# A change to a kernel

A Trainium2 kernel in raw Bass for eight cores. Each change is traced through the code before it is run; then its result is given, and at the end why.

## The inputs

From the reference program:

~~~python
kernel_name = 'mk_adaln_d1_jaxref_1024_f83685'
def setup_inputs(seed: int = 0):
    np.random.seed(seed)
    _w = jnp.asarray
    def _L0_attn_setup():
        import jax, jax.numpy as jnp
        import numpy as np
        B, S, D_IN = (4, 2048, 1024)
        D_Q = D_K = D_V = 1024
        key = jax.random.key(seed)
        ks = jax.random.split(key, 6)
        s = lambda d: 1.0 / np.sqrt(d)
        return {'x': jax.random.normal(ks[0], (B, S, D_IN), dtype=jnp.float32), 'Wk': jax.random.normal(ks[1], (D_K, D_IN), dtype=jnp.float32) * s(D_IN), 'Wq': jax.random.normal(ks[2], (D_Q, D_IN), dtype=jnp.float32) * s(D_IN), 'Wv': jax.random.normal(ks[3], (D_V, D_IN), dtype=jnp.float32) * s(D_IN), 'Wa': jax.random.normal(ks[4], (D_Q, D_K), dtype=jnp.float32) * s(D_K), 'Wb': jax.random.normal(ks[5], (D_V, D_V), dtype=jnp.float32) * s(D_V)}
    _L0_attn_in = _L0_attn_setup()
    def _L0_ffn_setup():
        import jax, jax.numpy as jnp
        import numpy as np
        BITS = 8
        LORA_RANK = 16
        LORA_ALPHA = 32
        SCALING = LORA_ALPHA / LORA_RANK
        def fake_quant_weight(w, bits=BITS):
            qmax = 2.0 ** (bits - 1) - 1
            scale = jnp.max(jnp.abs(w)) / qmax
            wq = jnp.clip(jnp.round(w / scale), -qmax - 1, qmax) * scale
            return w + jax.lax.stop_gradient(wq - w)
        def qat_lora_linear(x, W, b, A, B):
            Wq = fake_quant_weight(W)
            base = jnp.einsum('bsi,oi->bso', x, Wq) + b
            lora = jnp.einsum('bsr,or->bso', jnp.einsum('bsi,ri->bsr', x, A), B)
            return base + SCALING * lora
        key = jax.random.key(seed)
        ks = jax.random.split(key, 9)
        d, f = (1024, 4096)
        s_in = 1.0 / np.sqrt(d)
        s_ff = 1.0 / np.sqrt(f)
        return {'hidden_states': jax.random.normal(ks[0], (4, 2048, d), jnp.float32), 'W_fc': jax.random.normal(ks[1], (f, d), jnp.float32) * s_in, 'b_fc': jnp.zeros((f,), jnp.float32), 'A_fc': jax.random.normal(ks[2], (LORA_RANK, d), jnp.float32) * s_in, 'B_fc': jnp.zeros((f, LORA_RANK), jnp.float32), 'W_proj': jax.random.normal(ks[3], (d, f), jnp.float32) * s_ff, 'b_proj': jnp.zeros((d,), jnp.float32), 'A_proj': jax.random.normal(ks[4], (LORA_RANK, f), jnp.float32) * s_ff, 'B_proj': jnp.zeros((d, LORA_RANK), jnp.float32)}
    _L0_ffn_in = _L0_ffn_setup()
    _L0_c = _w((lambda *s: np.random.randn(*s).astype(np.float32) * 0.05)(4, 1024))
    _L0_wmod = _w((lambda *s: np.random.randn(*s).astype(np.float32) * 0.05)(1024, 6 * 1024) * (1024 ** -0.5))
    _d = {
        "L0_attn_x": _L0_attn_in["x"],
        "L0_attn_Wk": _L0_attn_in["Wk"],
        "L0_attn_Wq": _L0_attn_in["Wq"],
        "L0_attn_Wv": _L0_attn_in["Wv"],
        "L0_attn_Wa": _L0_attn_in["Wa"],
        "L0_attn_Wb": _L0_attn_in["Wb"],
        "L0_ffn_W_fc": _L0_ffn_in["W_fc"],
        "L0_ffn_b_fc": _L0_ffn_in["b_fc"],
        "L0_ffn_A_fc": _L0_ffn_in["A_fc"],
        "L0_ffn_B_fc": _L0_ffn_in["B_fc"],
        "L0_ffn_W_proj": _L0_ffn_in["W_proj"],
        "L0_ffn_b_proj": _L0_ffn_in["b_proj"],
        "L0_ffn_A_proj": _L0_ffn_in["A_proj"],
        "L0_ffn_B_proj": _L0_ffn_in["B_proj"],
        "L0_c": _L0_c,
        "L0_wmod": _L0_wmod,
    }
    _x0 = _d["L0_attn_x"]
    _d["L0_attn_x"] = jax.random.normal(jax.random.fold_in(jax.random.key(seed), 1), (4, 4096, 1024), dtype=_x0.dtype)
    del _x0
    return _d
~~~

## The kernel

This version passes the check below. Parts that the changes do not touch are left out, as marked.

~~~python
import numpy as np
import ml_dtypes
import concourse.bass as bass
import concourse.mybir as mybir
from concourse.bass_utils import run_bass_kernel_spmd
from concourse.alu_op_type import AluOpType as OP
from contextlib import ExitStack
F32 = mybir.dt.float32
BF16 = mybir.dt.bfloat16
AF = mybir.ActivationFunctionType
AX = mybir.AxisListType
S, OWN, D, FF, R = 4096, 2048, 1024, 4096, 16
NCH = 8
NQT = 16
NKT = 32
MAGIC = 12582912.0
SEG = ("sa", "ca", "ga", "sb", "cb", "gb")
SEG_COL = {"sa": 0, "ca": 1, "ga": 2, "sb": 3, "cb": 4, "gb": 5}
MACS = [8, 0, 8, 8, 8] + [0] * 11
AMAX_A = [0, 0, 3, 3, 3, 4, 4, 4, 4] + [0] * 7
AMAX_B = [0, 0, 2, 2, 2, 9, 8, 8, 8] + [0] * 7
QUANT_A = [0] * 10 + [5, 5, 5, 5, 5, 5]
QUANT_B = [0] * 9 + [6, 5, 5, 5, 5, 5, 3]
I_FIN = 9
N_EARLY = 6
NQO = 6
LOADS = []
FREED = []
SLOT = []
RING0 = (0, 1, 2, 3, 10, 11, 12, 13, 4, 5, 6, 7)
RING1 = (4, 5, 6, 7, 0, 1, 2, 3)
def _stage(kind, k, sem, count, slot):
    LOADS.append((kind, k))
    FREED.append((sem, count))
    SLOT.append(slot)
def _wm(k, slot):
    _stage("wm", k, "mac", k + 1, slot)
def _x(k, slot):
    _stage("x", k, "xnp" if k % 2 else "xn", k // 2 + 1, slot)
for _c in range(8):
    _stage("wa", _c, "wa", _c + 1, RING0[len(LOADS) % 12])
    _stage("wq", _c, "wq", _c + 1, RING0[len(LOADS) % 12])
for _c in range(8):
    _stage("wk", _c, "wk", _c + 1, RING0[len(LOADS) % 12])
for _k in range(4):
    _x(_k, RING0[len(LOADS) % 12])
for _k in range(16):
    _wm(_k, RING0[len(LOADS) % 12])
    if _k % 4 == 3:
        _x(4 + _k // 4, RING0[len(LOADS) % 12])
for _k in range(8, 32):
    _x(_k, RING1[len(LOADS) % 8])
N_X = len(LOADS)
for _k in range(8):
    _wm(16 + _k, len(LOADS) % 4)
for _c in range(8):
    _stage("wb", _c, "wb", _c + 1, len(LOADS) % 4)
for _c in range(8):
    _stage("wv", _c, "wv", _c + 1, len(LOADS) % 4)
N_START = len(LOADS)
RING = (0, 1, 2, 3, 8, 9)
_n = {"wm": 24, "am": 0, "qz": 0}
def _fill(kind, count):
    for _ in range(count):
        k = _n[kind]
        sem = {"wm": "mac", "am": "amx", "qz": "qz2"}[kind]
        _stage(kind, k, sem, k + 1, RING[(len(LOADS) - N_START) % 6])
        _n[kind] = k + 1
N_IT = []
for _i in range(NQT):
    _fill("am", AMAX_A[_i])
    _fill("qz", QUANT_A[_i])
    if _i >= 2:
        _fill("wm", MACS[_i])
    _fill("am", AMAX_B[_i])
    _fill("qz", QUANT_B[_i])
    if _i == NQT - 1:
        for _k in range(4):
            _stage("lo", _k, "lora", _k + 1, (8, 9, 2, 3)[_k])
    N_IT.append(len(LOADS))
PLACE = {what: n for n, what in enumerate(LOADS)}
BEFORE, USES = [], []
for _m in range(len(LOADS)):
    _same = [j for j in range(_m) if SLOT[j] == SLOT[_m]]
    BEFORE.append(_same[-1] if _same else None)
    USES.append(len(_same) + 1)
SEMS = (
    "ld0", "kset", "silu", "st0", "st1", "st2", "st3", "st4", "st5", "st6", "st7", "st8", "st9", "st10", "st11", "st12", "st13",
    "wa", "wq", "wk", "wv", "wb", "mac", "mpe", "mev", "gbst",
    "t2mm", "t2a", "mmm", "ma", "vmm", "vev",
    "bns", "lnv", "lstd", "rstd", "nmean", "xn", "xnp", "xtr", "kfe", "hown", "qmm", "qev",
    "qb0", "qb1", "qb2", "qb3", "ql0", "ql1",
    "sA", "sB", "mA", "nm", "expA", "expB", "corr", "resc", "linv",
    "trA", "trB", "tAe", "tBe", "pv", "ahv", "aht", "ahe", "op", "x1v", "ln2",
    "xr", "x1s0", "x1s1", "x1s2", "x1s3",
    "gmx", "amx", "amr", "amst", "amg", "fin", "lora", "qz1", "qz2",
    "qf0", "qf1", "qf2", "qf3", "qf4", "qf5", "qp0", "qp1", "qp2", "qp3", "qp4", "qp5",
    "std2", "rs2", "wf0", "wf1", "wf2", "wf3", "wf4", "wf5", "wf6", "wf7",
    "wp0", "wp1", "wp2", "wp3", "gbl", "gbs", "fx0", "fx1", "fxn", "ftr", "fh2",
    "l1mm", "l1e", "fc", "gelu", "l2mm", "l2e", "pj", "pjm", "rl0", "rl1", "radd",
    "outv", "outd0", "outd1",
)
def build():
    nc = bass.Bass("TRN2", target_bir_lowering=False, dynamic_dma_scratch_size=4096)
    def dram(name, shape, dt, kind):
        return nc.dram_tensor(name, shape, dt, kind=kind).ap()
    def din(name, shape, dt=F32):
        return dram(name, shape, dt, "ExternalInput")
    x_in = din("x_in", [S, D])
    ccol_in = din("ccol_in", [128, 8])
    wmod_in = din("wmod_in", [D, 6 * D])
    wk_in = din("wk_in", [D, D])
    wq_in = din("wq_in", [D, D])
    wv_in = din("wv_in", [8, 128, 1024])
    wa_in = din("wa_in", [D, D])
    wbT_in = din("wbT_in", [D, D])
    wfcT_in = din("wfcT_in", [D, FF])
    wpjT_in = din("wpjT_in", [FF, D])
    bfc_in = din("bfc_in", [128, 32])
    bpj_in = din("bpj_in", [1, D])
    lora_in = din("lora_in", [4, 128, 1024])
    idb_in = din("idb_in", [128, 128], BF16)
    out_hbm = dram("out", [OWN, D], F32, "ExternalOutput")
    x1_hbm = dram("x1_sc", [OWN, D], F32, "Internal")
    q_hbm = dram("q_sc", [NQT, 128, NCH, 128], BF16, "Internal")
    wfq_hbm = dram("wfq_sc", [D, FF], BF16, "Internal")
    wpq_hbm = dram("wpq_sc", [FF, D], BF16, "Internal")
    gb_hbm = dram("gb_sc", [1, D], F32, "Internal")
    am_hbm = dram("am_sc", [128, 2], F32, "Internal")
    es = ExitStack()
    def sb(name, cols, dt=F32):
        return es.enter_context(nc.sbuf_tensor(name, [128, cols], dt))
    KF = sb("KF", 32768, BF16)
    VT = sb("VT", 32768, BF16)
    R2 = sb("R2", 8192, BF16)
    R1 = sb("R1", 8192, BF16)
    R3 = sb("R3", 8192, BF16)
    ST = sb("ST", 4096)
    XR = sb("XR", 1024)
    MA = sb("MA", 2048)
    BC = sb("BC", 2304)
    QS = sb("QS", 2048, BF16)
    idb = sb("idb", 128, BF16)
    ones = sb("ones", 128)
    epsc = sb("epsc", 1)
    ccol = sb("ccol", 8)
    scol = sb("scol", 8)
    bfc = sb("bfc", 32)
    cols = {n: sb(n + "_col", 8) for n in ("sa", "ca", "sb", "cb")}
    bst = sb("bst", 24)
    mv = sb("mv", 64)
    std1 = sb("std1", 32)
    rstd1 = sb("rstd1", 32)
    nmr1 = sb("nmr1", 32)
    mv2 = sb("mv2", 32)
    std2 = sb("std2", 16)
    rstd2 = sb("rstd2", 16)
    mcol = sb("mcol", 16)
    lcol = sb("lcol", 16)
    amt = sb("amt", 64)
    amr = sb("amr", 2)
    amg = sb("amg", 2)
    inv = sb("inv", 2)
    inv2 = sb("inv2", 2)
    qsc = sb("qsc", 2)
    def stg(n):
        t = SLOT[n]
        if t < 4:
            return ST[:, t * 1024:(t + 1) * 1024]
        if t < 8:
            return R2[:, (t - 4) * 2048:(t - 3) * 2048].bitcast(F32)
        if t < 10:
            return R3[:, (t - 8) * 2048:(t - 7) * 2048].bitcast(F32)
        return VT[:, 8192 + (t - 10) * 2048:8192 + (t - 9) * 2048].bitcast(F32)
    wa_sb, wq_sb = VT[:, 16384:24576], VT[:, 24576:32768]
    wk_sb, t2_sb = KF[:, 16384:24576], KF[:, 24576:32768]
    wb_sb, wv_sb = R3[:], R1[:]
    m_sb, wvb = R1[:], R1[:]
    alphaA, alphaB, alphaT = R2[:, 0:2048], R2[:, 2048:4096], R2[:, 4096:8192]
    acc = [MA[:, 0:1024], MA[:, 1024:2048]]
    ga_bc = BC[:, 0:1024]
    amb = BC[:, 0:256]
    ah = BC[:, 1024:1536].bitcast(BF16)
    ahT = BC[:, 1536:2048].bitcast(BF16)
    qout = [MA[:, 0:512].bitcast(BF16), MA[:, 512:1024].bitcast(BF16)] + [
        R3[:, 4096 + j * 1024:4096 + (j + 1) * 1024] for j in range(4)]
    afc = BC[:, 0:512].bitcast(BF16)
    bfcB = BC[:, 512:1024].bitcast(BF16)
    apj = BC[:, 2048:2304].bitcast(BF16)
    bpjB = MA[:, 1024:1536].bitcast(BF16)
    l1 = MA[:, 1536:1792].bitcast(BF16)
    l2 = MA[:, 1792:2048].bitcast(BF16)
    hid_tiles = [R2, R1]
    gbs_bc, gbb_bc = ST[:, 2048:3072], ST[:, 3072:4096]
    res = [MA[:, 0:1024], XR[:]]
    tmp = BC[:, 1024:1536]
    def hid(oc):
        return hid_tiles[oc // 16][:, (oc % 16) * 512:(oc % 16 + 1) * 512]
    def q_bank(n):
        return n % 4 if n < 24 else 4 + n % 2
    def head_bank(t):
        return BTA if t == 14 else BTB
    def proj_bank(t):
        return 0 if t == 14 else BO
    def ff_bank(kt):
        return 2 + kt % 2 if kt < 4 else BTA + kt % 2
    def tokens_after(n):
        if n < 8:
            return 8 + n // 2 if n % 2 == 1 else None
        return n + 4 if n < 24 else None
    def qring(n):
        t = n % 8
        if t < 4:
            return BC[:, 1024 + t * 256:1024 + (t + 1) * 256].bitcast(BF16)
        return XR[:, (t - 4) * 256:(t - 3) * 256].bitcast(BF16)
    def h2(tb):
        return R3[:, (tb % 2) * 4096:(tb % 2 + 1) * 4096]
    def kf(half, ic, t0, n):
        o = half * 16384 + ic * 2048 + t0
        return KF[:, o:o + n]
    def kf_tile(kt):
        half, t0 = kt // 16, (kt % 16) * 128
        return KF[:, half * 16384:(half + 1) * 16384].rearrange(
            "p (i t) -> p i t", i=8)[:, :, t0:t0 + 128]
    PS = es.enter_context(nc.psum_tensor("PS", [128, 4096], F32))
    def bank(b):
        return PS[:, b * 512:(b + 1) * 512]
    def bankT(b):
        return PS[:, b * 512:(b + 1) * 512].bitcast(BF16)
    pE = PS[:, 0:2048]
    pO = PS[:, 2048:3072]
    BO, BTA, BTB = 4, 6, 7
    COL_BANK = {0: 4, 1: 5, 3: 7, 4: 7}
    sm = {n: es.enter_context(nc.semaphore("s_" + n)) for n in SEMS}
    def st_wait(e, n):
        e.wait_ge(sm["st%d" % SLOT[n]], 16 * USES[n])
    def seg_src(k):
        seg, kc = SEG[k // 8], k % 8
        c0 = SEG_COL[seg] * 1024
        return wmod_in[kc * 128:(kc + 1) * 128, c0:c0 + 1024]
    def w_src(k):
        if k < 32:
            ic, fq = k // 4, k % 4
            return wfcT_in[ic * 128:(ic + 1) * 128, fq * 1024:(fq + 1) * 1024]
        return wpjT_in[(k - 32) * 128:(k - 31) * 128, :]
    def w_dst(k):
        if k < 32:
            ic, fq = k // 4, k % 4
            return wfq_hbm[ic * 128:(ic + 1) * 128, fq * 1024:(fq + 1) * 1024]
        return wpq_hbm[(k - 32) * 128:(k - 31) * 128, :]
    def src_of(kind, k):
        if kind == "wm":
            return seg_src(k)
        if kind == "x":
            return x_in[k * 128:(k + 1) * 128, :]
        if kind in ("am", "qz"):
            return w_src(k)
        if kind == "lo":
            return lora_in[k]
        if kind == "wv":
            return wv_in[k]
        w = {"wa": wa_in, "wq": wq_in, "wk": wk_in, "wb": wbT_in}[kind]
        return w[k * 128:(k + 1) * 128, :]
    def qstore_sem(k):
        return "q%s%d" % ("f" if k < 32 else "p", k % NQO)
    def qstore_count(k):
        return sum(1 for j in range(0 if k < 32 else 32, k + 1) if j % NQO == k % NQO)
    def all_stored(e, ks):
        for j in range(NQO):
            e.wait_ge(sm[qstore_sem(max(k for k in ks if k % NQO == j))],
                      16 * qstore_count(max(k for k in ks if k % NQO == j)))
    with nc.Block() as blk:
        @blk.sync
        def _(e):
            e.dma_start(out=ccol[:], in_=ccol_in).then_inc(sm["ld0"], 16)
            e.dma_start(out=idb[:], in_=idb_in).then_inc(sm["ld0"], 16)
            e.dma_start(out=bfc[:], in_=bfc_in).then_inc(sm["ld0"], 16)
            def load(n):
                if BEFORE[n] is not None:
                    e.wait_ge(sm[FREED[BEFORE[n]][0]], FREED[BEFORE[n]][1])
                if SLOT[n] in (8, 9) and BEFORE[n] is None:
                    e.wait_ge(sm["vmm"], 16)
                e.dma_start(out=stg(n), in_=src_of(*LOADS[n])
                            ).then_inc(sm["st%d" % SLOT[n]], 16)
            n_q = PLACE[("x", 20)]
            for n in range(n_q):
                load(n)
            e.wait_ge(sm["qb0"], 16 * 8)
            for i in range(2):
                e.dma_start(out=QS[:, i * 1024:(i + 1) * 1024], in_=q_hbm[i]
                            ).then_inc(sm["ql%d" % i], 16)
            for n in range(n_q, N_START):
                load(n)
            n = N_START
            for i in range(NQT):
                if i >= 1 and i + 1 < NQT:
                    e.wait_ge(sm["sB"], i)
                    if (i + 1) % 4 == 0:
                        e.wait_ge(sm["qb%d" % ((i + 1) // 4)], 16 * 8)
                    p = (i + 1) % 2
                    e.dma_start(out=QS[:, p * 1024:(p + 1) * 1024], in_=q_hbm[i + 1]
                                ).then_inc(sm["ql%d" % p], 16)
                while n < N_IT[i]:
                    load(n)
                    n += 1
            wf3 = wfq_hbm.rearrange("(i p) f -> p i f", p=128)
            kf3 = KF[:].rearrange("p (i f) -> p i f", i=8)
            def wf_load(j):
                e.dma_start(out=kf3[:, :, j * 512:(j + 1) * 512],
                            in_=wf3[:, :, j * 512:(j + 1) * 512]).then_inc(sm["wf%d" % j], 16)
            def fx_load(kt):
                if kt >= 2:
                    e.wait_ge(sm["fxn"], kt - 1)
                e.dma_start(out=ST[:, (kt % 2) * 1024:(kt % 2 + 1) * 1024],
                            in_=x1_hbm[kt * 128:(kt + 1) * 128, :]
                            ).then_inc(sm["fx%d" % (kt % 2)], 16)
            e.wait_ge(sm["qz2"], 64)
            e.wait_ge(sm["x1s0"], 64)
            fx_load(0)
            fx_load(1)
            all_stored(e, range(32))
            e.wait_ge(sm["sB"], NQT)
            e.wait_ge(sm["hown"], 4)
            wf_load(0)
            wf_load(1)
            e.wait_ge(sm["gbst"], 16)
            e.wait_ge(sm["lora"], 4)
            e.dma_start(out=gbs_bc, in_=gb_hbm.to_broadcast([128, D])
                        ).then_inc(sm["gbl"], 16)
            e.dma_start(out=gbb_bc, in_=bpj_in.to_broadcast([128, D])).then_inc(sm["gbl"], 16)
            wf_load(2)
            fx_load(2)
            wf_load(3)
            fx_load(3)
            for j in range(4, 8):
                wf_load(j)
            all_stored(e, range(32, 64))
            e.wait_ge(sm["pv"], NQT)
            wp3 = wpq_hbm.rearrange("(h p) o -> p h o", p=128)
            vt3 = VT[:].rearrange("p (h o) -> p h o", h=32)
            for j in range(4):
                e.dma_start(out=vt3[:, j * 8:(j + 1) * 8, :], in_=wp3[:, j * 8:(j + 1) * 8, :]
                            ).then_inc(sm["wp%d" % j], 16)
            for tb in range(4):
                for tt in range(4):
                    kt = tb * 4 + tt
                    s = kt % 2
                    if tb < 3:
                        if tt == 0:
                            e.wait_ge(sm["x1s%d" % (tb + 1)], 64)
                        fx_load(kt + 4)
                    if kt >= 2:
                        e.wait_ge(sm["outd%d" % s], 16 * (kt // 2))
                    if kt == 1:
                        e.wait_ge(sm["x1s3"], 64)
                        e.wait_ge(sm["ln2"], 16)
                    e.dma_start(out=res[s], in_=x1_hbm[kt * 128:(kt + 1) * 128, :]
                                ).then_inc(sm["rl%d" % s], 16)
        @blk.gpsimd
        def _(e):
            e.memset(ones[:], 1.0)
            e.memset(epsc[:], 1e-5).then_inc(sm["kset"], 1)
            def cast(kind, c, dst):
                n = PLACE[(kind, c)]
                st_wait(e, n)
                e.tensor_copy(out=dst[:, c * 1024:(c + 1) * 1024], in_=stg(n)
                              ).then_inc(sm[kind], 1)
            for c in range(8):
                cast("wq", c, wq_sb)
            for c in range(8):
                cast("wk", c, wk_sb)
            e.wait_ge(sm["qmm"], 32)
            for c in range(8):
                cast("wb", c, wb_sb)
            for c in range(8):
                cast("wv", c, wv_sb)
            def quant_store(k):
                e.wait_ge(sm["qz2"], k + 1)
                e.dma_start(out=w_dst(k), in_=qout[k % NQO]).then_inc(sm[qstore_sem(k)], 16)
            qk = 0
            for i in range(NQT + 2):
                t = i - 2
                if i == 5:
                    e.wait_ge(sm["mev"], 6)
                    e.dma_start(out=gb_hbm, in_=ga_bc[0:1, :]).then_inc(sm["gbst"], 16)
                if t >= 0:
                    if t == 0:
                        for b in range(4):
                            e.wait_ge(sm["qb%d" % b], 16 * 8)
                    else:
                        e.wait_ge(sm["x1s%d" % ((t - 1) // 4)], 16 * ((t - 1) % 4 + 1))
                        e.wait_ge(sm["ln2"], t)
                    e.dma_start(out=XR[:], in_=x_in[t * 128:(t + 1) * 128, :]
                                ).then_inc(sm["xr"], 16)
                if i == I_FIN:
                    e.wait_ge(sm["amr"], 2)
                    e.dma_start(out=am_hbm, in_=amr[:]).then_inc(sm["amst"], 16)
                    e.wait_ge(sm["amst"], 16)
                    e.wait_ge(sm["gbst"], 16)
                    e.dma_start(out=amb, in_=am_hbm.rearrange("p m -> (p m)")[None, :]
                                .to_broadcast([128, 256])).then_inc(sm["amg"], 16)
                if t >= 0:
                    e.wait_ge(sm["x1v"], 2 * (t + 1))
                    e.dma_start(out=x1_hbm[t * 128:(t + 1) * 128, :], in_=XR[:]
                                ).then_inc(sm["x1s%d" % (t // 4)], 16)
                if i < NQT:
                    for _j in range(QUANT_A[i] + QUANT_B[i]):
                        quant_store(qk)
                        qk += 1
            e.wait_ge(sm["gbs"], 2)
            for kt in range(16):
                s = kt % 2
                e.wait_ge(sm["rl%d" % s], 16 * (kt // 2 + 1))
                e.tensor_tensor(out=res[s], in0=res[s], in1=gbb_bc, op=OP.add
                                ).then_inc(sm["radd"], 1)
                if kt >= 1:
                    e.wait_ge(sm["outv"], 2 * kt)
                    e.dma_start(out=out_hbm[(kt - 1) * 128:kt * 128, :], in_=res[(kt - 1) % 2]
                                ).then_inc(sm["outd%d" % ((kt - 1) % 2)], 16)
            e.wait_ge(sm["outv"], 32)
            e.dma_start(out=out_hbm[15 * 128:16 * 128, :], in_=res[1]
                        ).then_inc(sm["outd1"], 16)
            e.wait_ge(sm["outd0"], 16 * 8)
            e.wait_ge(sm["outd1"], 16 * 8)
            e.engine_nop()
        @blk.vector
        def _(e):
            def mac(k):
                n = PLACE[("wm", k)]
                seg, kc = k // 8, k % 8
                st_wait(e, n)
                if kc == 0:
                    if seg >= 2:
                        e.wait_ge(sm["mpe"], seg - 1)
                    if k == 0:
                        e.wait_ge(sm["silu"], 1)
                    e.tensor_scalar(out=acc[seg % 2], in0=stg(n), scalar1=scol[:, 0:1],
                                    scalar2=None, op0=OP.mult).then_inc(sm["mac"], 1)
                else:
                    e.wait_ge(sm["mac"], k)
                    e.scalar_tensor_tensor(out=acc[seg % 2], in0=stg(n),
                                           scalar=scol[:, kc:kc + 1], in1=acc[seg % 2],
                                           op0=OP.mult, op1=OP.add).then_inc(sm["mac"], 1)
            def col_evict(seg):
                e.wait_ge(sm["mpe"], seg + 1)
                e.tensor_scalar(out=cols[SEG[seg]][:], in0=bank(COL_BANK[seg])[:, 0:8],
                                scalar1=1.0 if SEG[seg] in ("ca", "cb") else 0.0,
                                scalar2=None, op0=OP.add).then_inc(sm["mev"], 1)
            def gate_evict(seg, nself):
                e.wait_ge(sm["mpe"], seg + 1)
                e.tensor_copy(out=ga_bc, in_=pO).then_inc(sm["gmx"], 1)
                e.wait_ge(sm["gmx"], 3 * nself - 2)
                e.scalar_tensor_tensor(out=acc[seg % 2], in0=ga_bc, scalar=-1.0, in1=ga_bc,
                                       op0=OP.mult, op1=OP.max).then_inc(sm["gmx"], 1)
                e.tensor_scalar(out=ga_bc, in0=ga_bc, scalar1=0.0, scalar2=2.0, op0=OP.is_ge,
                                op1=OP.mult)
                e.wait_ge(sm["gmx"], 3 * nself - 1)
                e.tensor_scalar(out=acc[seg % 2], in0=acc[seg % 2], scalar1=0.25, scalar2=None, op0=OP.max
                                ).then_inc(sm["gmx"], 1)
                e.wait_ge(sm["gmx"], 3 * nself)
                e.scalar_tensor_tensor(out=ga_bc, in0=ga_bc, scalar=-1.0, in1=acc[seg % 2],
                                       op0=OP.add, op1=OP.mult).then_inc(sm["mev"], 1)
            def ln_stats(k):
                n = PLACE[("x", k)]
                st_wait(e, n)
                o = (k % 2) * 12
                e.bn_stats(out=bst[:, o:o + 6], in_=stg(n)[:, 0:512])
                e.bn_stats(out=bst[:, o + 6:o + 12], in_=stg(n)[:, 512:1024]
                           ).then_inc(sm["bns"], 1)
                e.wait_ge(sm["bns"], k + 1)
                e.bn_aggr(out=mv[:, 2 * k:2 * k + 2], in_=bst[:, o:o + 12]).then_inc(sm["lnv"], 1)
            def ln_apply(k):
                n = PLACE[("x", k)]
                e.wait_ge(sm["lstd"], k + 1)
                e.reciprocal(out=rstd1[:, k:k + 1], in_=std1[:, k:k + 1]).then_inc(sm["rstd"], 1)
                e.wait_ge(sm["rstd"], k + 1)
                if k % 2 == 1:
                    e.scalar_tensor_tensor(out=nmr1[:, k:k + 1], in0=mv[:, 2 * k:2 * k + 1],
                                           scalar=-1.0, in1=rstd1[:, k:k + 1], op0=OP.mult,
                                           op1=OP.mult).then_inc(sm["nmean"], 1)
                else:
                    if k == 8:
                        e.wait_ge(sm["xnp"], 4)
                    if k == 16:
                        e.wait_ge(sm["t2mm"], 16)
                    e.tensor_scalar(out=VT[:, k * 1024:(k + 1) * 1024], in0=stg(n),
                                    scalar1=mv[:, 2 * k:2 * k + 1], scalar2=rstd1[:, k:k + 1],
                                    op0=OP.subtract, op1=OP.mult).then_inc(sm["xn"], 1)
            def own_block(b):
                e.wait_ge(sm["kfe"], 4 * (b + 1))
                if b == 0:
                    e.wait_ge(sm["mev"], 2)
                if b >= 2:
                    e.wait_ge(sm["qmm"], 8 * (b - 1))
                for ic in range(8):
                    i_ = e.tensor_scalar(out=R3[:, (b % 2) * 4096 + ic * 512:
                                                (b % 2) * 4096 + (ic + 1) * 512],
                                         in0=kf(0, ic, b * 512, 512),
                                         scalar1=cols["ca"][:, ic:ic + 1],
                                         scalar2=cols["sa"][:, ic:ic + 1],
                                         op0=OP.mult, op1=OP.add)
                i_.then_inc(sm["hown"], 1)
            for k in range(4):
                ln_stats(k)
                if k >= 1:
                    ln_apply(k - 1)
            for j in range(16):
                mac(j)
                if j % 4 == 3:
                    k = 4 + j // 4
                    ln_stats(k)
                    ln_apply(k - 1)
                if j == 13:
                    col_evict(0)
            ln_apply(7)
            col_evict(1)
            own_block(0)
            for k in range(8, 32):
                ln_stats(k)
                if k > 8:
                    ln_apply(k - 1)
                if k in (9, 14, 21):
                    own_block({9: 1, 14: 2, 21: 3}[k])
            ln_apply(31)
            def amax(k):
                n = PLACE[("am", k)]
                st_wait(e, n)
                e.tensor_reduce(out=amt[:, k:k + 1], in_=stg(n), axis=AX.X, op=OP.max,
                                apply_absolute_value=True).then_inc(sm["amx"], 1)
            def quant1(k):
                n = PLACE[("qz", k)]
                st_wait(e, n)
                e.tensor_scalar(out=stg(n), in0=stg(n), scalar1=inv[:, k // 32:k // 32 + 1],
                                scalar2=MAGIC, op0=OP.mult, op1=OP.add).then_inc(sm["qz1"], 1)
            def scales():
                e.wait_ge(sm["amx"], 64)
                for m in range(2):
                    e.tensor_reduce(out=amr[:, m:m + 1], in_=amt[:, m * 32:(m + 1) * 32],
                                    axis=AX.X, op=OP.max).then_inc(sm["amr"], 1)
            def scales2():
                e.wait_ge(sm["amg"], 16)
                e.tensor_reduce(out=amg[:], in_=amb.rearrange("p (q m) -> p m q", m=2),
                                axis=AX.X, op=OP.max).then_inc(sm["fin"], 1)
                e.wait_ge(sm["fin"], 1)
                e.reciprocal(out=inv2[:], in_=amg[:]).then_inc(sm["fin"], 1)
                e.tensor_scalar(out=qsc[:], in0=amg[:], scalar1=1.0 / 127.0, scalar2=None,
                                op0=OP.mult).then_inc(sm["fin"], 1)
                e.wait_ge(sm["fin"], 2)
                e.tensor_scalar(out=inv[:], in0=inv2[:], scalar1=127.0, scalar2=None,
                                op0=OP.mult).then_inc(sm["fin"], 1)
                e.tensor_scalar(out=inv2[:], in0=inv2[:], scalar1=254.0, scalar2=None,
                                op0=OP.mult).then_inc(sm["fin"], 1)
                e.wait_ge(sm["fin"], 5)
            def lora_ops():
                e.memset(l1, 0.0)
                e.memset(l2, 0.0)
                for k, (dst, w, sc) in enumerate(((afc, 1024, None), (bfcB, 1024, inv2[:, 0:1]),
                                                  (apj, 512, None), (bpjB, 1024, inv2[:, 1:2]))):
                    n = PLACE[("lo", k)]
                    st_wait(e, n)
                    if sc is None:
                        e.tensor_copy(out=dst, in_=stg(n)[:, 0:w]).then_inc(sm["lora"], 1)
                    else:
                        e.tensor_scalar(out=dst, in0=stg(n)[:, 0:w], scalar1=sc, scalar2=None,
                                        op0=OP.mult).then_inc(sm["lora"], 1)
            def head_scale(t):
                e.wait_ge(sm["aht"], t + 1)
                for ic in range(8):
                    i_ = e.tensor_scalar(out=ahT[:, ic * 128:(ic + 1) * 128],
                                         in0=bankT(head_bank(t))[:, ic * 128:(ic + 1) * 128],
                                         scalar1=cols["ca"][:, ic:ic + 1],
                                         scalar2=cols["sa"][:, ic:ic + 1],
                                         op0=OP.mult, op1=OP.add)
                i_.then_inc(sm["ahe"], 1)
# ... lines 575 to 587 left out
            def sums(t):
                c, m = (t % 2) * 8, (t % 2) * 8
                e.wait_ge(sm["expB"], t + 1)
                e.scalar_tensor_tensor(out=lcol[:, c + 2:c + 3], in0=lcol[:, c:c + 1],
                                       scalar=mcol[:, m + 4:m + 5], in1=lcol[:, c + 1:c + 2],
                                       op0=OP.mult, op1=OP.add).then_inc(sm["linv"], 1)
                e.wait_ge(sm["linv"], 2 * t + 1)
                e.reciprocal(out=lcol[:, c + 3:c + 4], in_=lcol[:, c + 2:c + 3]
                             ).then_inc(sm["linv"], 1)
            def evict_a(i, g):
                b_ = BTB if i == NQT - 1 and g == 1 else BTA
                e.wait_ge(sm["trA"], 2 * i + g + 1)
                e.tensor_copy(out=alphaT[:, g * 1024:(g + 1) * 1024], in_=bankT(b_)
                              ).then_inc(sm["tAe"], 1)
            def ff_norm(kt):
                e.wait_ge(sm["fx%d" % (kt % 2)], 16 * (kt // 2 + 1))
                if kt >= 2:
                    e.wait_ge(sm["ftr"], kt - 1)
                e.tensor_scalar(out=QS[:, (kt % 2) * 1024:(kt % 2 + 1) * 1024],
                                in0=ST[:, (kt % 2) * 1024:(kt % 2 + 1) * 1024],
                                scalar1=mv2[:, 2 * kt:2 * kt + 1], scalar2=rstd2[:, kt:kt + 1],
                                op0=OP.subtract, op1=OP.mult).then_inc(sm["fxn"], 1)
# ... lines 610 to 624 left out
            def ff_l1(tb):
                e.wait_ge(sm["l1mm"], tb + 1)
                e.tensor_copy(out=l1, in_=bank(BTA)).then_inc(sm["l1e"], 1)
            mk, ak, qk = 16, 0, 0
            for i in range(NQT):
                m = (i % 2) * 8
                if i >= 1:
# ... lines 632 to 662 left out
                for _j in range(QUANT_B[i]):
                    quant1(qk)
                    qk += 1
                if i == NQT - 1:
                    lora_ops()
                e.wait_ge(sm["sB"], i + 1)
                e.tensor_reduce(out=mcol[:, m + 2:m + 3], in_=pE, axis=AX.X, op=OP.max,
                                negate=True).then_inc(sm["nm"], 1)
# ... lines 671 to 679 left out
                if i == 1:
                    for g in range(16):
# ... lines 682 to 685 left out
                        e.tensor_tensor(out=wvb[:, o:o + 512],
                                        in0=bank((6, 7, 4, 5)[g % 4]),
                                        in1=ga_bc[:, (g % 2) * 512:(g % 2 + 1) * 512], op=OP.mult
                                        ).then_inc(sm["vev"], 1)
                if i == NQT - 1:
                    e.wait_ge(sm["rs2"], 1)
                    ff_norm(0)
# ... lines 693 to 750 left out
        def _(e):
            e.wait_ge(sm["ld0"], 48)
            e.activation(out=scol[:], in_=ccol[:], func=AF.Silu).then_inc(sm["silu"], 1)
            def cast(kind, c, dst):
                n = PLACE[(kind, c)]
                st_wait(e, n)
                e.activation(out=dst[:, c * 1024:(c + 1) * 1024], in_=stg(n), func=AF.Copy
                             ).then_inc(sm[kind], 1)
            def std_dev(k):
                e.wait_ge(sm["lnv"], k + 1)
                e.activation(out=std1[:, k:k + 1], in_=mv[:, 2 * k + 1:2 * k + 2], func=AF.Sqrt,
                             bias=epsc[:, 0:1]).then_inc(sm["lstd"], 1)
            def keys(k):
                e.wait_ge(sm["xtr"], k + 1)
                if k == 16:
                    e.wait_ge(sm["mmm"], 16)
                e.activation(out=kf_tile(k),
                             in_=bankT(BTA + k % 2).rearrange("p (i t) -> p i t", i=8),
                             func=AF.Copy).then_inc(sm["kfe"], 1)
            def ln_apply(k):
                n = PLACE[("x", k)]
                st_wait(e, n)
                e.wait_ge(sm["nmean"], k // 2 + 1)
                if k == 17:
                    e.wait_ge(sm["t2mm"], 16)
                e.activation(out=VT[:, k * 1024:(k + 1) * 1024], in_=stg(n), func=AF.Identity,
                             scale=rstd1[:, k:k + 1], bias=nmr1[:, k:k + 1]
                             ).then_inc(sm["xnp"], 1)
            def queries(n):
                oc = n % 8
                e.wait_ge(sm["qmm"], n + 1)
                if n >= 8 and n % 8 == 0:
                    e.wait_ge(sm["qb%d" % (n // 8 - 1)], 16 * 8)
                e.activation(out=qring(n), in_=bank(q_bank(n)), func=AF.Copy,
                             scale=cols["ca"][:, oc:oc + 1]).then_inc(sm["qev"], 1)
            def query_store(n):
                b, oc = n // 8, n % 8
                e.wait_ge(sm["qev"], n + 1)
                e.dma_start(out=q_hbm[b * 4:(b + 1) * 4, :, oc, :].rearrange("a p q -> p a q"),
                            in_=qring(n).rearrange("p (a q) -> p a q", a=4)
                            ).then_inc(sm["qb%d" % b], 16)
            def fold1(g):
                e.wait_ge(sm["t2mm"], g + 1)
                e.activation(out=t2_sb[:, g * 512:(g + 1) * 512], in_=bank(g % 8), func=AF.Copy
                             ).then_inc(sm["t2a"], 1)
            def fold2(g):
                e.wait_ge(sm["mmm"], g + 1)
                e.activation(out=m_sb[:, g * 512:(g + 1) * 512], in_=bank(g % 6), func=AF.Copy
                             ).then_inc(sm["ma"], 1)
# ... lines 800 to 827 left out
            def next_tokens(k):
                if k + 3 < 32:
                    std_dev(k + 3)
                if k + 2 < 32 and k % 2 == 1:
                    ln_apply(k + 2)
                keys(k)
# ... lines 834 to 843 left out
            def evict_b(i, g):
                e.wait_ge(sm["trB"], 2 * i + g + 1)
                o = 2048 + g * 1024
                b_ = BTB if i == NQT - 1 and g == 1 else BTA
                e.activation(out=alphaT[:, o:o + 1024], in_=bankT(b_), func=AF.Copy
                             ).then_inc(sm["tBe"], 1)
            def quant2(k):
                e.wait_ge(sm["qz1"], k + 1)
                if k >= NQO:
                    e.wait_ge(sm[qstore_sem(k - NQO)], 16 * qstore_count(k - NQO))
                if k == 0:
                    e.wait_ge(sm["mev"], 6)
                e.activation(out=qout[k % NQO], in_=stg(PLACE[("qz", k)]), func=AF.Copy,
                             bias=-MAGIC).then_inc(sm["qz2"], 1)
            def heads(i):
                c = (i % 2) * 8
                e.wait_ge(sm["pv"], i + 1)
                e.wait_ge(sm["linv"], 2 * i + 2)
                if i >= 1:
                    e.wait_ge(sm["aht"], i)
                e.activation(out=ah, in_=pO, func=AF.Copy, scale=lcol[:, c + 3:c + 4]
                             ).then_inc(sm["ahv"], 1)
            qk = 0
            for i in range(NQT):
                m, c = (i % 2) * 8, (i % 2) * 8
                if i >= 1:
# ... lines 870 to 921 left out
            for tb in range(4):
                for oc in range(32):
                    e.wait_ge(sm["fc"], tb * 32 + oc + 1)
                    if tb == 0 and oc == 0:
                        e.wait_ge(sm["pv"], 16)
                    if tb == 0 and oc == 16:
                        e.wait_ge(sm["op"], 32)
# ... lines 929 to 938 left out
        def _(e):
            def mm(out, lhsT, rhs, k, n):
                return e.matmul(out=out, lhsT=lhsT, rhs=rhs, start=(k == 0), stop=(k == n - 1))
            def t2(g, c):
                kc, h = g // 2, g % 2
                return mm(bank(g % 8), wa_sb[:, c * 1024 + kc * 128:c * 1024 + (kc + 1) * 128],
                          wq_sb[:, c * 1024 + h * 512:c * 1024 + (h + 1) * 512], c, 8)
# ... lines 946 to 957 left out
            def tokens(k):
                e.wait_ge(sm["xnp" if k % 2 else "xn"], k // 2 + 1)
                if k == 0:
                    e.wait_ge(sm["ld0"], 48)
                if k >= 2:
                    e.wait_ge(sm["kfe"], k - 1)
                for ic in range(8):
                    i_ = e.transpose(out=bankT(BTA + k % 2)[:, ic * 128:(ic + 1) * 128],
                                     in_=VT[:, k * 1024 + ic * 128:k * 1024 + (ic + 1) * 128],
                                     identity=idb[:])
                i_.then_inc(sm["xtr"], 1)
# ... lines 969 to 981 left out
            def mod_cols(seg):
                e.wait_ge(sm["mac"], 8 * (seg + 1))
                for ic in range(8):
                    i_ = e.matmul(out=bank(COL_BANK[seg])[:, ic:ic + 1],
                                  lhsT=acc[seg % 2][:, ic * 128:(ic + 1) * 128],
                                  rhs=ones[:, 0:1], start=True, stop=True)
                i_.then_inc(sm["mpe"], 1)
            def mod_gate(seg):
                e.wait_ge(sm["mac"], 8 * (seg + 1))
                for h in range(2):
                    i_ = e.matmul(out=bank(BO + h), lhsT=ones[:],
                                  rhs=acc[seg % 2][:, h * 512:(h + 1) * 512],
                                  start=True, stop=True)
                i_.then_inc(sm["mpe"], 1)
            def vfold(ic):
                for h in range(2):
                    b_ = (6, 7, 4, 5)[(2 * ic + h) % 4]
                    for c in range(8):
                        i_ = mm(bank(b_),
                                wv_sb[:, ic * 1024 + c * 128:ic * 1024 + (c + 1) * 128],
                                wb_sb[:, c * 1024 + h * 512:c * 1024 + (h + 1) * 512], c, 8)
                    i_.then_inc(sm["vmm"], 1)
            def query_mm(n):
                b, oc = n // 8, n % 8
                if oc == 0:
                    e.wait_ge(sm["hown"], b + 1)
                if n >= 4 and n < 24:
                    e.wait_ge(sm["qev"], n - 3)
                elif n >= 26:
                    e.wait_ge(sm["qev"], n - 1)
                for ic in range(8):
                    i_ = mm(bank(q_bank(n)), m_sb[:, ic * 1024 + oc * 128:ic * 1024 + (oc + 1) * 128],
                            R3[:, (b % 2) * 4096 + ic * 512:(b % 2) * 4096 + (ic + 1) * 512],
                            ic, 8)
                i_.then_inc(sm["qmm"], 1)
# ... lines 1017 to 1030 left out
            def scores(i, half, part):
                p = i % 2
                for oc in (2 * part, 2 * part + 1):
                    for jb in range(4):
                        i_ = mm(bank(jb), QS[:, p * 1024 + oc * 128:p * 1024 + (oc + 1) * 128],
                                kf(half, oc, jb * 512, 512), oc, 8)
                if part == 3:
                    i_.then_inc(sm["sB" if half else "sA"], 1)
            def flip(alpha, g, sem, b_=BTA):
                for j in range(8):
                    jb = g * 8 + j
                    i_ = e.transpose(out=bankT(b_)[:, j * 128:(j + 1) * 128],
                                     in_=alpha[:, jb * 128:(jb + 1) * 128], identity=idb[:])
                i_.then_inc(sm[sem], 1)
            def values(i, j0, j1):
                for jc in range(j0, j1):
                    for vc in range(2):
                        i_ = mm(bank(BO + vc), alphaT[:, jc * 128:(jc + 1) * 128],
                                VT[:, jc * 1024 + vc * 512:jc * 1024 + (vc + 1) * 512], jc, 32)
                if j1 == 32:
                    i_.then_inc(sm["pv"], 1)
            def heads_t(t):
                e.wait_ge(sm["ahv"], t + 1)
                for ic in range(8):
                    i_ = e.transpose(out=bankT(head_bank(t))[:, ic * 128:(ic + 1) * 128],
                                     in_=ah[:, ic * 128:(ic + 1) * 128], identity=idb[:])
                i_.then_inc(sm["aht"], 1)
            def out_proj(t):
                e.wait_ge(sm["ahe"], t + 1)
                for vc in range(2):
                    for ic in range(8):
                        i_ = mm(bank(proj_bank(t) + vc), ahT[:, ic * 128:(ic + 1) * 128],
                                wvb[:, ic * 1024 + vc * 512:ic * 1024 + (vc + 1) * 512], ic, 8)
                    i_.then_inc(sm["op"], 1)
            e.wait_ge(sm["qev"], 24)
            e.wait_ge(sm["kfe"], 16)
            for i in range(NQT):
                e.wait_ge(sm["ql%d" % (i % 2)], 16 * (i // 2 + 1))
                if i == 5:
# ... lines 1070 to 1135 left out
                flip(alphaA, 0, "trA")
                if i == NQT - 1:
                    flip(alphaA, 1, "trA", BTB)
                if i >= 2:
                    values(i - 1, 28, 32)
                if i < NQT - 1:
                    e.wait_ge(sm["tAe"], 2 * i + 1)
                    flip(alphaA, 1, "trA")
            def ff_tokens(kt):
                e.wait_ge(sm["fxn"], kt + 1)
                if kt >= 2:
                    e.wait_ge(sm["fh2"], kt - 1)
                for ic in range(8):
                    i_ = e.transpose(out=bankT(ff_bank(kt))[:, ic * 128:(ic + 1) * 128],
                                     in_=QS[:, (kt % 2) * 1024 + ic * 128:
                                            (kt % 2) * 1024 + (ic + 1) * 128], identity=idb[:])
                i_.then_inc(sm["ftr"], 1)
            def ff_l1(tb):
                e.wait_ge(sm["fh2"], 4 * (tb + 1))
                if tb == 0:
                    e.wait_ge(sm["lora"], 4)
                for ic in range(8):
                    i_ = mm(bank(BTA), afc[:, ic * 128:(ic + 1) * 128],
                            h2(tb)[:, ic * 512:(ic + 1) * 512], ic, 8)
                i_.then_inc(sm["l1mm"], 1)
            def ff_group(tb, G):
# ... lines 1162 to 1170 left out
                if tb == 0:
                    e.wait_ge(sm["wf%d" % G], 16)
                for j in range(4):
                    e.matmul(out=bank((G * 4 + j) % 8),
                             lhsT=bfcB[32 * j:32 * (j + 1), G * 128:(G + 1) * 128],
                             rhs=l1[32 * j:32 * (j + 1), :], start=True, stop=False)
                for j in range(4):
# ... lines 1178 to 1182 left out
                    for ic in range(8):
                        o = ic * 4096 + oc * 128
                        i_ = e.matmul(out=bank(oc % 8), lhsT=KF[:, o:o + 128],
                                      rhs=h2(tb)[:, ic * 512:(ic + 1) * 512],
                                      start=False, stop=(ic == 7))
# ... lines 1188 to 1213 left out
            for tb in range(4):
# ... lines 1215 to 1222 left out
                for tt in range(4):
                    kt = tb * 4 + tt
                    for vc in range(2):
                        if kt > 0:
                            e.wait_ge(sm["pjm"], 2 * (kt - 1) + vc + 1)
                        for hc in range(32):
                            if tb == 0 and tt == 0 and vc == 0 and hc % 8 == 0:
                                e.wait_ge(sm["wp%d" % (hc // 8)], 16)
                            o = hc * 1024 + vc * 512
                            e.matmul(out=bank(BO + vc), lhsT=hid(hc)[:, tt * 128:(tt + 1) * 128],
                                     rhs=VT[:, o:o + 512], start=(hc == 0), stop=False)
                        if tt == 0 and vc == 0:
                            e.wait_ge(sm["l2e"], 4 * (tb + 1))
# ... lines 1236 to 1248 left out
_NC_CACHE = {}
def _get_nc():
    if "nc" not in _NC_CACHE:
        _NC_CACHE["nc"] = build()
    return _NC_CACHE["nc"]
# ... lines 1254 to 1256 left out
    def f32(a):
        return np.ascontiguousarray(np.asarray(a, dtype=np.float32))
# ... lines 1259 to 1307 left out
~~~

## The check

Each version is built for the chip and then run in the instruction-level simulator with its race detector on. The run must end, and the outputs must be finite and agree with the reference within bounds. A version can fail by a data race, a semaphore race, a deadlock, NaN or inf, wrong values, a read of memory that it has not written, or a refusal by the build. The simulator fills memory that was never written with NaN and refuses most reads of bytes that still belong to an earlier tile.

## Change 1, to the kernel above

~~~diff
--- before.py
+++ after.py
@@ -7,6 +7,7 @@
 from contextlib import ExitStack
 F32 = mybir.dt.float32
 BF16 = mybir.dt.bfloat16
+I8 = mybir.dt.int8
 AF = mybir.ActivationFunctionType
 AX = mybir.AxisListType
 S, OWN, D, FF, R = 4096, 2048, 1024, 4096, 16
@@ -23,7 +24,7 @@
 QUANT_B = [0] * 9 + [6, 5, 5, 5, 5, 5, 3]
 I_FIN = 9
 N_EARLY = 6
-NQO = 6
+NQO = 8
 LOADS = []
 FREED = []
 SLOT = []
@@ -94,7 +95,7 @@
     "trA", "trB", "tAe", "tBe", "pv", "ahv", "aht", "ahe", "op", "x1v", "ln2",
     "xr", "x1s0", "x1s1", "x1s2", "x1s3",
     "gmx", "amx", "amr", "amst", "amg", "fin", "lora", "qz1", "qz2",
-    "qf0", "qf1", "qf2", "qf3", "qf4", "qf5", "qp0", "qp1", "qp2", "qp3", "qp4", "qp5",
+    "qf0", "qf1", "qf2", "qf3", "qf4", "qf5", "qf6", "qf7", "qp0", "qp1", "qp2", "qp3", "qp4", "qp5", "qp6", "qp7",
     "std2", "rs2", "wf0", "wf1", "wf2", "wf3", "wf4", "wf5", "wf6", "wf7",
     "wp0", "wp1", "wp2", "wp3", "gbl", "gbs", "fx0", "fx1", "fxn", "ftr", "fh2",
     "l1mm", "l1e", "fc", "gelu", "l2mm", "l2e", "pj", "pjm", "rl0", "rl1", "radd",
@@ -123,8 +124,8 @@
     out_hbm = dram("out", [OWN, D], F32, "ExternalOutput")
     x1_hbm = dram("x1_sc", [OWN, D], F32, "Internal")
     q_hbm = dram("q_sc", [NQT, 128, NCH, 128], BF16, "Internal")
-    wfq_hbm = dram("wfq_sc", [D, FF], BF16, "Internal")
-    wpq_hbm = dram("wpq_sc", [FF, D], BF16, "Internal")
+    wfq_hbm = dram("wfq_sc", [D, FF], I8, "Internal")
+    wpq_hbm = dram("wpq_sc", [FF, D], I8, "Internal")
     gb_hbm = dram("gb_sc", [1, D], F32, "Internal")
     am_hbm = dram("am_sc", [128, 2], F32, "Internal")
     es = ExitStack()
@@ -182,8 +183,8 @@
     amb = BC[:, 0:256]
     ah = BC[:, 1024:1536].bitcast(BF16)
     ahT = BC[:, 1536:2048].bitcast(BF16)
-    qout = [MA[:, 0:512].bitcast(BF16), MA[:, 512:1024].bitcast(BF16)] + [
-        R3[:, 4096 + j * 1024:4096 + (j + 1) * 1024] for j in range(4)]
+    qout = [MA[:, j * 256:(j + 1) * 256].bitcast(I8) for j in range(4)] + [
+        R3[:, 4096 + j * 512:4096 + (j + 1) * 512].bitcast(I8) for j in range(4)]
     afc = BC[:, 0:512].bitcast(BF16)
     bfcB = BC[:, 512:1024].bitcast(BF16)
     apj = BC[:, 2048:2304].bitcast(BF16)
@@ -303,11 +304,6 @@
                 while n < N_IT[i]:
                     load(n)
                     n += 1
-            wf3 = wfq_hbm.rearrange("(i p) f -> p i f", p=128)
-            kf3 = KF[:].rearrange("p (i f) -> p i f", i=8)
-            def wf_load(j):
-                e.dma_start(out=kf3[:, :, j * 512:(j + 1) * 512],
-                            in_=wf3[:, :, j * 512:(j + 1) * 512]).then_inc(sm["wf%d" % j], 16)
             def fx_load(kt):
                 if kt >= 2:
                     e.wait_ge(sm["fxn"], kt - 1)
@@ -318,29 +314,15 @@
             e.wait_ge(sm["x1s0"], 64)
             fx_load(0)
             fx_load(1)
-            all_stored(e, range(32))
             e.wait_ge(sm["sB"], NQT)
-            e.wait_ge(sm["hown"], 4)
-            wf_load(0)
-            wf_load(1)
             e.wait_ge(sm["gbst"], 16)
             e.wait_ge(sm["lora"], 4)
             e.dma_start(out=gbs_bc, in_=gb_hbm.to_broadcast([128, D])
                         ).then_inc(sm["gbl"], 16)
             e.dma_start(out=gbb_bc, in_=bpj_in.to_broadcast([128, D])).then_inc(sm["gbl"], 16)
-            wf_load(2)
             fx_load(2)
-            wf_load(3)
             fx_load(3)
-            for j in range(4, 8):
-                wf_load(j)
-            all_stored(e, range(32, 64))
-            e.wait_ge(sm["pv"], NQT)
-            wp3 = wpq_hbm.rearrange("(h p) o -> p h o", p=128)
-            vt3 = VT[:].rearrange("p (h o) -> p h o", h=32)
-            for j in range(4):
-                e.dma_start(out=vt3[:, j * 8:(j + 1) * 8, :], in_=wp3[:, j * 8:(j + 1) * 8, :]
-                            ).then_inc(sm["wp%d" % j], 16)
+            all_stored(e, range(64))
             for tb in range(4):
                 for tt in range(4):
                     kt = tb * 4 + tt
@@ -399,6 +381,24 @@
                     e.wait_ge(sm["gbst"], 16)
                     e.dma_start(out=amb, in_=am_hbm.rearrange("p m -> (p m)")[None, :]
                                 .to_broadcast([128, 256])).then_inc(sm["amg"], 16)
+                if i == NQT:
+                    all_stored(e, range(64))
+                    e.wait_ge(sm["sB"], NQT)
+                    e.wait_ge(sm["hown"], 4)
+                    wf3 = wfq_hbm.rearrange("(i p) f -> p i f", p=128)
+                    kf3 = KF[:].rearrange("p (i f) -> p i f", i=8)
+                    for j in range(8):
+                        e.dma_start(out=kf3[:, :, j * 512:(j + 1) * 512],
+                                    in_=wf3[:, :, j * 512:(j + 1) * 512]
+                                    ).then_inc(sm["wf%d" % j], 16)
+                if i == NQT + 1:
+                    e.wait_ge(sm["pv"], NQT)
+                    wp3 = wpq_hbm.rearrange("(h p) o -> p h o", p=128)
+                    vt3 = VT[:].rearrange("p (h o) -> p h o", h=32)
+                    for j in range(4):
+                        e.dma_start(out=vt3[:, j * 8:(j + 1) * 8, :],
+                                    in_=wp3[:, j * 8:(j + 1) * 8, :]
+                                    ).then_inc(sm["wp%d" % j], 16)
                 if t >= 0:
                     e.wait_ge(sm["x1v"], 2 * (t + 1))
                     e.dma_start(out=x1_hbm[t * 128:(t + 1) * 128, :], in_=XR[:]
~~~

### Trace

**1. Hunks in order.**
- `I8` is added. `NQO` goes 6→8, giving new semaphores qf6, qf7, qp6, qp7.
- `wfq_hbm` and `wpq_hbm` become int8.
- `qout` becomes eight 1024-byte buffers: four in `MA[:, 0:1024]`, four in `R3[:, 4096:6144]`.
- Sync loses `wf_load`, the wp loads, and the waits on `all_stored(e, range(32))`, hown 4 and pv 16. It gets one `all_stored(e, range(64))` before the residual loop.
- GpSimd gets the eight wf loads at i = 16 and the four wp loads at i = 17, int8 into bf16 KF and VT.

**2. Names and counts.** Semaphores in `SEMS`, line by line: 17+9+6+12+6+9+11+5+9+16+10+11+11+3 = 135, under the 256 on the core, of which some are reserved. `qstore_sem(k)` yields qf0..qf7 and qp0..qp7, all declared. QUANT_A sums to 30 and QUANT_B to 6+25+3 = 34, so 64 stores are issued, the last at i = 15.

**3. The staging buffers.** `MA[:, j*256:(j+1)*256]` is 256 fp32 = 1024 bytes, so 1024 int8 columns. `R3[:, 4096+j*512:...]` is 512 bf16 = 1024 bytes. Each matches the 1024 columns of `stg(n)`. The eight ranges are disjoint. The MA part ends at column 1024, where `bpjB` starts. The R3 part ends at 6144, inside the old 4096..8192. Slots 8 and 9 cover only R3 0..4096. No neighbour is touched.

**4. Are the first writes still safe?** `quant2(0)` keeps `e.wait_ge(sm["mev"], 6)`; the last of those six increments is the gb gate, after the acc buffers. R3's upper half held `wb_sb`, read by vfold. In the vector order the i = 1 block that reads the folded banks lies before the late quant work (QUANT_A starts at i = 10, QUANT_B at 9), and `quant2` waits on qz1 from that vector work. The first lines of that block are left out, but each vev product reads a bank whose fold must have ended. The range is a subset of the old one, so no new bytes are exposed.

**5. Reuse and semaphore sharing.**
- k = 8: quant2 waits qf0 ≥ 16·1, then overwrites `qout[0]`, whose store has landed.
- k = 32: it waits `qstore_sem(24)` = qf0 at 16·4 = 64 (j = 0, 8, 16, 24).
- k = 40: it waits qp0 at 16.
- k = 63: it waits qp7 for k = 55, count 3, value 48.

Can two stores on one semaphore be in flight together? Store k+8 needs qz2 of k+8, which followed the wait for store k. At the 32 boundary the semaphore changes name. One store per semaphore is pending at a time.

**6. Does `all_stored(range(64))` cover the first 32?** For each j it takes only max k = 56+j, so it waits qp_j ≥ 64 and never names qf. Is wfq then read before it lands? quant2(32+j) waits qf_j ≥ 64 for every j from 0 to 7, and then increments qz2. GpSimd waits that qz2 in `quant_store(32+j)`. So all qf completions precede the stores of 32..39 and everything after. Sync reaches the same facts through qp. Covered transitively.

**7. Values.** quant1 leaves round(w·127/amax)+MAGIC in fp32, and quant2 subtracts MAGIC exactly. The extreme is 127 times a few ulps, which rounds to 127, so int8 holds it. Int8 integers are exact in bf16, so the matmuls see the former numbers. The output of quant2 is SBUF, where the PSUM write-dtype rule does not apply.

**8. The casting loads.** The Trainium skill's DMA page ties a cast during DMA to GpSimd, and these are issued with gpsimd's `e.dma_start`. The stores are int8 to int8, with no cast. Shapes: kf3 slice [128, 8, 512] against wf3 [128, 8, 512]; vt3 [128, 8, 1024] against wp3 likewise. Partitions are dim 0 on the SBUF side. Eight wf pieces tile each 4096-wide i block; four wp pieces tile h = 0..31. Each increments its semaphore by 16, as PE's `wf` and `wp` waits expect.

Could the carveout, `dynamic_dma_scratch_size=4096`, be too small? A load has 128·8 = 1024 contiguous runs, about 64 per engine plus a completion. At 16 bytes each over 16 engines that is near 17 KB per side. The skill puts each ring on 16 partitions: if the 4096 is bytes per partition, 64 KiB. One load fits on that reading. How the queue throttles twelve in a row is not stated, so a residual doubt stays.

**9. KF and VT reuse.** The wf loads follow `sB` ≥ 16 and `hown` ≥ 4, so the final scores and own blocks have finished reading KF. The wp loads follow `pv` ≥ 16, the last values. Those are the waits removed from sync, repeated on the new issuer.

**10. Deadlock on GpSimd?** At i = 16, XR for t = 14 is loaded before the new waits, so the vector residual for 14 is not held. All 64 stores were issued at i ≤ 15. sB 16 needs scores(15), with its QS load issued by sync and no t = 14 store behind it. At i = 17, XR for t = 15 is again issued first, then pv 16 is awaited; pv comes from `values` on PE through trA/tAe, trB/tBe. x1v 32 follows pv instead of preceding it. The residual is partly left out, but the printed waits make no cycle. A larger NQO only loosens quant2.

**11. Sync without pv.** fx_load(2) and (3) wait fxn 1 and 2 and no longer sit behind wf loads. gbs/gbb still wait lora 4. fx_load(4) waits x1s1 and fxn 3; PE's ff_tokens feed that, and wf is not a precondition printed there. res[0] in MA waits all stores, so the qout buffers have been read. res[1] in XR waits x1s3 64 and ln2 16. h2(1) lands over qout 4..7 only after fx_load(4), behind `all_stored`. VT is not written by sync's late loads any more, so pv has nothing left to guard there.

**12. Weighing.** No fault appears. The riskiest new access is the wfq read into KF, closed by `all_stored(e, range(64))` with step 6's chain and `e.wait_ge(sm["sB"], NQT)`. The open doubt is the software descriptor ring and the int8 cast's acceptance, on which nothing printed objects. The forecast is a pass.

Verdict before the run: it passes the check (chance of passing: 83 in 100).

### Result

The version passed the check. It also gave the right result on a Trainium2 chip.

## Why change 1 passed

A near version failed with a data race:

~~~text
RaceCondition: Single-core race (core 0)
WRITE(MA) without proper synchronization with prior op READ(MA) that updates s_qp0 to 80, but this WRITE only waited on s_qp0 >= 64. Both are SDMA packets (numbered per (queue, engine) ring, over the whole run, in the order their producers registered them): prior is packets on SWDGE queue 0 (qPoolDynamic) engines 0,1,2,3,4,5,6,7,8,9,10,11,12,13,14,15 (#91 on engine 0); current is packets on HWDGE queue of SP (qSPDynamicHW) engines 0,1,2,3,4,5,6,7,8,9,10,11,12,13,14,15 (#278 on engine 0): different DMA queues, and nothing but a waited semaphore orders packets across queues. Remedy: wait the ear [cut]
[cut]
~~~

From that version to this one:

~~~diff
--- before.py
+++ after.py
@@ -25,5 +25,5 @@
 I_FIN = 9
 N_EARLY = 6
-NQO = 6
+NQO = 8
 LOADS = []
 FREED = []
@@ -96,5 +96,5 @@
     "xr", "x1s0", "x1s1", "x1s2", "x1s3",
     "gmx", "amx", "amr", "amst", "amg", "fin", "lora", "qz1", "qz2",
-    "qf0", "qf1", "qf2", "qf3", "qf4", "qf5", "qp0", "qp1", "qp2", "qp3", "qp4", "qp5",
+    "qf0", "qf1", "qf2", "qf3", "qf4", "qf5", "qf6", "qf7", "qp0", "qp1", "qp2", "qp3", "qp4", "qp5", "qp6", "qp7",
     "std2", "rs2", "wf0", "wf1", "wf2", "wf3", "wf4", "wf5", "wf6", "wf7",
     "wp0", "wp1", "wp2", "wp3", "gbl", "gbs", "fx0", "fx1", "fxn", "ftr", "fh2",
@@ -185,5 +185,5 @@
     ahT = BC[:, 1536:2048].bitcast(BF16)
     qout = [MA[:, j * 256:(j + 1) * 256].bitcast(I8) for j in range(4)] + [
-        R3[:, 4096 + j * 512:4096 + (j + 1) * 512].bitcast(I8) for j in range(8)]
+        R3[:, 4096 + j * 512:4096 + (j + 1) * 512].bitcast(I8) for j in range(4)]
     afc = BC[:, 0:512].bitcast(BF16)
     bfcB = BC[:, 512:1024].bitcast(BF16)
@@ -323,4 +323,5 @@
             fx_load(2)
             fx_load(3)
+            all_stored(e, range(64))
             for tb in range(4):
                 for tt in range(4):
~~~

The weak spot is sync's first residual load, `e.dma_start(out=res[s], in_=x1_hbm[...])` for kt = 0. `res[0]` is `MA[:, 0:1024]`, exactly the bytes of `qout[0]` to `qout[3]`, which GpSimd's stores read. At kt = 0 that load has no wait of its own on those stores. The new `all_stored(e, range(64))` before the loop supplies it: with `NQO = 8` it waits every qp semaphore at 64, the full four stores each.

The near version lacks that line and used `NQO = 6`, so qp0 counted k = 36, 42, 48, 54, 60 and ended at 80. Of sync's waits before that load, the one that reached furthest into those stores was `qz2` ≥ 64. Behind that stood quant2(60), which had waited for the store of 54, qp0 ≥ 64. The store of 60, reading `qout[0]`, was unordered. The message states this: a read of MA raising qp0 to 80 against a write that knew only 64. Sync writes MA only through `res[0]`; For kt ≥ 2 that load waits `outd0`, which GpSimd raises only after its own `all_stored(e, range(64))` at i = 16, so kt = 0 is the load named.

In the starting kernel `all_stored(e, range(32, 64))` stood on sync before the wp loads and protected this load too. The deciding rule comes from the message and the Trainium skill: DMAs on different queues have no order of themselves, and a waited full completion count gives it.

The trace in hindsight. The forecast was right. Step 11 decided it: "res[0] in MA waits all stores, so the qout buffers have been read."

Step 6 is false in "all qf completions precede the stores of 32..39": quant2(32) waits only qf0 ≥ 64, so the store of 32 can go out while the store of 31, on qf7, is pending. By quant2's own store waits, taken in order, only the last stores on qf0 to qf_j precede store 32+j; the later `all_stored` still covers everything.

Step 9 errs in "Those are the waits removed from sync": of the three it names, only `hown` and `pv` left sync, which keeps its `sB` wait.

Step 12 called the read into KF the riskiest access; the near run failed at MA instead. Step 8's ring estimate was a guess. The build, the simulator and the chip run settle the ring and cast doubts for these sizes. Steps 4 and 10 rested partly on left-out lines.

To carry over. When DMA loads and their waits move to another queue, check what else those waits guarded on the old one: here a later load on sync into a buffer that stores on GpSimd's queue still read. Compare the store semaphore's final count with the count the writer has waited for.
